# A change to a kernel

A Trainium2 kernel in Tile for eight cores. Each change is traced through the code before it is run; then its result is given, and at the end why.

## The inputs

From the reference program:

~~~python
kernel_name = 'mk_conv_preact_d2_conv_nchw384_ac6828'
~~~

The reference program's inputs, by name, type and shape, before any split over the cores:

~~~text
x: bfloat16 [4, 384, 64, 64]
L0_conv_ln_w: bfloat16 [384]
L0_conv_ln_b: bfloat16 [384]
L0_conv_in_proj_w: bfloat16 [1536, 384]
L0_conv_conv_w: bfloat16 [768, 1, 4]
L0_conv_conv_b: bfloat16 [768]
L0_conv_x_proj_w: bfloat16 [56, 768]
L0_conv_dt_w: bfloat16 [768, 24]
L0_conv_dt_b: bfloat16 [768]
L0_conv_A_log: bfloat16 [768, 16]
L0_conv_D: bfloat16 [768]
L0_conv_out_proj_w: bfloat16 [384, 768]
L1_conv_qkv_w: bfloat16 [1152, 384]
L1_conv_proj_w: bfloat16 [384, 384]
L1_conv_proj_b: bfloat16 [384]
~~~

## The kernel

This version passes the check below.

~~~python
from concourse import mybir
import concourse.bass as bass
from concourse.masks import make_identity
from concourse.libnrt import PhysicalAddress, get_dma_mask_from_physical, logical_to_physical_core_id
from concourse.mybir import AluOpType as Op, ActivationFunctionType as AF
BF, F16, F32 = mybir.dt.bfloat16, mybir.dt.float16, mybir.dt.float32
T = 512
NCH = 8
HALF = T // 2
GROUPS = [list(range(8))]
def input_shard_spec():
    return {
        "x": (("core_a", "core_b"), None, None, None),
        "L0_conv_dt_w": ("hbm", None),
        "L0_conv_dt_b": ("hbm",),
        "L0_conv_A_log": ("hbm", None),
        "L0_conv_D": ("hbm",),
    }
def kernel(tc, ins, outs):
    nc = tc.nc
    v, s, g, pe, sy = nc.vector, nc.scalar, nc.gpsimd, nc.tensor, nc.sync
    out = outs[0]
    xin = ins["x"]
    x_cl = xin[0].rearrange("c h w -> c (h w)")
    pid = sy.partition_id()
    half = pid % 2
    out_scr = nc.dram_tensor("out_scr", [4, 8, 128, 3, T], BF)
    c_scr = nc.dram_tensor("c_scr", [NCH, 16, T], F16)
    def csl(ap):
        return ap
    import contextlib
    es = contextlib.ExitStack()
    const = es.enter_context(tc.sbuf_pool(name="const", bufs=1))
    idb = const.tile([128, 128], BF, name="idb")
    idh = const.tile([128, 128], F16, name="idh")
    make_identity(nc, idb[:])
    make_identity(nc, idh[:])
    ones_h = const.tile([128, 128], F16, name="ones_h")
    g.memset(ones_h[:], 1.0)
    ones_f = const.tile([128, 128], F32, name="ones_f")
    g.memset(ones_f[:], 1.0)
    mh = const.tile([128, 1], F32, name="mh")
    g.memset(mh[:], -0.5)
    ind = const.tile([128, 3, 32], F32, name="ind")
    indT = const.tile([32, 3, 128], F32, name="indT")
    g.memset(ind[:], 1.0 / 12.0)
    g.memset(indT[:], 1.0)
    for i in range(3):
        g.affine_select(out=ind[:, i], in_=ind[:, i], compare_op=Op.is_ge, fill=0.0, base=128 * i, pattern=[[-12, 32]], channel_multiplier=1)
        g.affine_select(out=ind[:, i], in_=ind[:, i], compare_op=Op.is_ge, fill=0.0, base=11 - 128 * i, pattern=[[12, 32]], channel_multiplier=-1)
        g.affine_select(out=indT[:, i], in_=indT[:, i], compare_op=Op.is_ge, fill=0.0, base=128 * i, pattern=[[1, 128]], channel_multiplier=-12)
        g.affine_select(out=indT[:, i], in_=indT[:, i], compare_op=Op.is_ge, fill=0.0, base=11 - 128 * i, pattern=[[-1, 128]], channel_multiplier=12)
    x2 = const.tile([128, 3, NCH, HALF], F32, name="x2")
    yr_d = [nc.dram_tensor(f"yr{c}", [2, 128, 3, HALF], BF) for c in range(NCH)]
    st1 = const.tile([128, 3, NCH, 2], F32, name="st1")
    str_ = const.tile([128, 2, 6], F32, name="str_")
    opT = const.tile([128, 6, 384], BF, name="opT")
    qkT = const.tile([128, 3, 8, 2, 64], BF, name="qkT")
    vT = const.tile([128, 3, 384], BF, name="vT")
    pjT = const.tile([128, 3, 384], BF, name="pjT")
    pjb = const.tile([128, 3], F32, name="pjb")
    mamba = es.enter_context(contextlib.ExitStack())
    mc = mamba.enter_context(tc.sbuf_pool(name="mc", bufs=1))
    win = mc.tile([128, 3, 1152], F16, name="win")
    wbias = mc.tile([128, 9], F32, name="wbias")
    xpT = mc.tile([128, 6, 64], BF, name="xpT")
    dtT = mc.tile([24, 384], BF, name="dtT")
    cdg = mc.tile([128, 24, 128], BF, name="cdg")
    ddg = mc.tile([128, 3, 128], BF, name="ddg")
    cb = mc.tile([128, 6], F32, name="cb")
    dtb = mc.tile([128, 3], F32, name="dtb")
    Aneg = mc.tile([128, 3, 16], F32, name="Aneg")
    srep = mc.tile([128, 3, 128], F16, name="srep")
    gnp = mc.tile([128, 3, 3], F32, name="gnp")
    b0 = mc.tile([128, 1], F32, name="b0")
    halo = mc.tile([128, 6, 3], F16, name="halo")
    v.memset(halo[:], 0.0)
    carry = [mc.tile([128, 16], F32, name=f"carry{i}") for i in range(3)]
    with tc.sbuf_pool(name="ld", bufs=1) as ld, tc.psum_pool(name="ps0", bufs=2) as ps0:
        xk = ld.tile([128, 3, 4096], BF, name="xk")
        for q in range(4):
            for i in range(3):
                (sy if i != 1 else g).dma_start(out=xk[:, i, q * 1024:(q + 1) * 1024], in_=x_cl[i * 128:(i + 1) * 128, q * 1024:(q + 1) * 1024])
        wn = ld.tile([128, 9, 384], BF, name="wn")
        inw = ins["L0_conv_in_proj_w"]
        def rows3(dst, src):
            sy.dma_start(out=dst, in_=src.rearrange("(i p) c -> p i c", p=128))
        rows3(wn[:, 0:3], inw[bass.ds(half * 384, 384), :])
        rows3(wn[:, 3:6], inw[bass.ds(384 - half * 384, 384), :])
        rows3(wn[:, 6:9], inw[bass.ds(768 + half * 384, 384), :])
        xpn = ld.tile([56, 768], BF, name="xpn")
        xpw = ins["L0_conv_x_proj_w"]
        sy.dma_start(out=xpn[:, 0:384], in_=xpw[:, bass.ds(half * 384, 384)])
        sy.dma_start(out=xpn[:, 384:768], in_=xpw[:, bass.ds(384 - half * 384, 384)])
        dtn = ld.tile([128, 3, 24], BF, name="dtn")
        rows3(dtn[:], ins["L0_conv_dt_w"][:, :])
        smalls = ld.tile([128, 64], BF, name="smalls")
        cwn = ld.tile([128, 6, 4], BF, name="cwn")
        cw = ins["L0_conv_conv_w"].rearrange("d o k -> d (o k)")
        rows3(cwn[:, 0:3], cw[bass.ds(half * 384, 384), :])
        rows3(cwn[:, 3:6], cw[bass.ds(384 - half * 384, 384), :])
        def col(dst, src):
            sy.dma_start(out=dst, in_=src.rearrange("(i p) -> p i", p=128))
        cbv = ins["L0_conv_conv_b"]
        col(smalls[:, 0:3], cbv[bass.ds(half * 384, 384)])
        col(smalls[:, 3:6], cbv[bass.ds(384 - half * 384, 384)])
        col(smalls[:, 6:9], ins["L0_conv_dt_b"][:])
        col(smalls[:, 9:12], ins["L0_conv_D"][:])
        col(smalls[:, 12:15], ins["L0_conv_ln_w"][:])
        col(smalls[:, 15:18], ins["L0_conv_ln_b"][:])
        col(smalls[:, 18:21], ins["L1_conv_proj_b"][:])
        aln = ld.tile([128, 3, 16], BF, name="aln")
        rows3(aln[:], ins["L0_conv_A_log"][:, :])
        opn = ld.tile([128, 3, 768], BF, name="opn")
        rows3(opn[:], ins["L0_conv_out_proj_w"][:, :])
        qkn = ld.tile([128, 9, 384], BF, name="qkn")
        rows3(qkn[:], ins["L1_conv_qkv_w"][:, :])
        pjn = ld.tile([128, 3, 384], BF, name="pjn")
        rows3(pjn[:], ins["L1_conv_proj_w"][:, :])
        sm = ld.tile([128, 21], F32, name="sm")
        v.tensor_copy(sm[:], smalls[:, 0:21])
        v.tensor_copy(cb[:], smalls[:, 0:6])
        v.tensor_copy(dtb[:], smalls[:, 6:9])
        v.tensor_copy(pjb[:], smalls[:, 18:21])
        s.activation(Aneg[:], aln[:], AF.Exp)
        v.tensor_scalar(Aneg[:], Aneg[:], -1.0, None, Op.mult)
        wT = ld.tile([128, 3, 1152], BF, name="wT")
        for k in range(3):
            for j in range(3):
                pt = ps0.tile([128, 512], BF, name="pt")
                for q in range(3):
                    pe.transpose(pt[:, q * 128:(q + 1) * 128], wn[:, 3 * j + q, k * 128:(k + 1) * 128], idb[:])
                s.copy(wT[:, k, j * 384:(j + 1) * 384], pt[:, 0:384])
        lnrep = ld.tile([128, 3, 128], BF, name="lnrep")
        for k in range(3):
            v.tensor_scalar(lnrep[:, k], ones_h[:], sm[:, 12 + k:13 + k], None, Op.mult)
        meanb = ld.tile([128, 1152], F32, name="meanb")
        for j in range(3):
            pm = ps0.tile([128, 512], F32, name="pm")
            for k in range(3):
                pe.matmul(pm[:, 0:384], lnrep[:, k], wT[:, k, j * 384:(j + 1) * 384], start=(k == 0), stop=(k == 2))
            s.mul(meanb[:, j * 384:(j + 1) * 384], pm[:, 0:384], 1.0 / 384.0)
        wc = ld.tile([128, 3, 1152], F32, name="wc")
        for k in range(3):
            v.scalar_tensor_tensor(wc[:, k], wT[:, k], sm[:, 12 + k:13 + k], meanb[:], Op.mult, Op.subtract)
        pb = ps0.tile([128, 512], F32, name="pm")
        for j in range(9):
            for k in range(3):
                pe.matmul(pb[:, j:j + 1], wT[:, k, j * 128:(j + 1) * 128], smalls[:, 15 + k:16 + k], start=(k == 0), stop=(k == 2))
        v.tensor_copy(wbias[:], pb[:, 0:9])
        mv = ld.tile([128, 3, 2], F32, name="mv")
        for i in range(3):
            if i < 2:
                bs = ld.tile([128, 8, 6], F32, name=f"bs{i}")
                for q in range(8):
                    v.bn_stats(bs[:, q], xk[:, i, q * 512:(q + 1) * 512])
                v.bn_aggr(mv[:, i], bs[:].rearrange("p a b -> p (a b)"))
                msq = ld.tile([128, 1], F32, name=f"msq{i}")
                v.tensor_tensor(msq[:], mv[:, i, 0:1], mv[:, i, 0:1], Op.mult)
                v.tensor_tensor(mv[:, i, 1:2], mv[:, i, 1:2], msq[:], Op.add)
            else:
                junk = ld.tile([128, 1024], BF, name="junk")
                acc = ld.tile([128, 4, 2], F32, name="acc")
                for q in range(4):
                    s.activation(junk[:], xk[:, i, q * 1024:(q + 1) * 1024], AF.Copy, accum_out=acc[:, q, 0:1])
                    s.activation(junk[:], xk[:, i, q * 1024:(q + 1) * 1024], AF.Square, accum_out=acc[:, q, 1:2])
                v.tensor_reduce(out=mv[:, i], in_=acc[:].rearrange("p a b -> p b a"), axis=mybir.AxisListType.X, op=Op.add)
                v.tensor_scalar(mv[:, i], mv[:, i], 1.0 / 4096.0, None, Op.mult)
        def group_params(stat_list, dst, tagp):
            pg = ps0.tile([128, 512], F32, name="pm")
            for n, (i, ap) in enumerate(stat_list):
                pe.matmul(pg[0:32, 0:2], ind[:, i], ap, start=(n == 0), stop=(n == len(stat_list) - 1))
            gs = ld.tile([32, 4], F32, name=f"gs{tagp}")
            v.tensor_copy(gs[:, 0:2], pg[0:32, 0:2])
            v.tensor_tensor(gs[:, 2:3], gs[:, 0:1], gs[:, 0:1], Op.mult)
            v.tensor_tensor(gs[:, 1:2], gs[:, 1:2], gs[:, 2:3], Op.subtract)
            v.tensor_scalar(gs[:, 1:2], gs[:, 1:2], 1e-5, None, Op.add)
            g.tensor_tensor(gs[:, 1:2], gs[:, 1:2], mh[0:32, 0:1], Op.pow)
            v.scalar_tensor_tensor(gs[:, 2:3], gs[:, 0:1], -1.0, gs[:, 1:2], Op.mult, Op.mult)
            pg2 = ps0.tile([128, 512], F32, name="pm")
            for i in range(3):
                pe.matmul(pg2[:, 4 * i:4 * i + 3], indT[:, i], gs[:, 0:3], start=True, stop=True)
            v.tensor_copy(dst[:], pg2[:, 0:12].rearrange("p (i f) -> p i f", f=4)[:, :, 0:3])
        group_params([(i, mv[:, i]) for i in range(3)], gnp, "a")
        for k in range(3):
            v.tensor_scalar(win[:, k], wc[:, k], gnp[:, k, 1:2], None, Op.mult)
            v.tensor_scalar(srep[:, k], ones_h[:], gnp[:, k, 1:2], None, Op.mult)
        pb0 = ps0.tile([128, 512], F32, name="pm")
        for k in range(3):
            pe.matmul(pb0[:, 0:1], ones_f[:], gnp[:, k, 2:3], start=(k == 0), stop=(k == 2))
        v.tensor_scalar(b0[:], pb0[:, 0:1], 1.0 / 384.0, None, Op.mult)
        pt = ps0.tile([128, 512], BF, name="pt")
        for k in range(6):
            pe.transpose(pt[:, k * 64:k * 64 + 56], xpn[:, k * 128:(k + 1) * 128], idb[0:56, 0:56])
        v.memset(xpT[:], 0.0)
        ptv = pt[:, 0:384].rearrange("p (k e) -> p k e", e=64)
        v.tensor_copy(xpT[:, :, 0:24], ptv[:, :, 0:24])
        v.tensor_copy(xpT[:, :, 48:64], ptv[:, :, 24:40])
        v.tensor_copy(xpT[:, :, 32:48], ptv[:, :, 40:56])
        pt = ps0.tile([128, 512], BF, name="pt")
        for i in range(3):
            pe.transpose(pt[0:24, i * 128:(i + 1) * 128], dtn[:, i], idb[:])
        v.tensor_copy(dtT[:], pt[0:24, 0:384])
        g.tensor_tensor(cdg[:], idb[:].unsqueeze(1).to_broadcast([128, 24, 128]), cwn[:].rearrange("p j k -> p (j k)").unsqueeze(2).to_broadcast([128, 24, 128]), Op.mult)
        g.tensor_tensor(ddg[:], idb[:].unsqueeze(1).to_broadcast([128, 3, 128]), smalls[:, 9:12].unsqueeze(2).to_broadcast([128, 3, 128]), Op.mult)
        def later_weights():
            for k in range(6):
                pt = ps0.tile([128, 512], BF, name="pt")
                for o in range(3):
                    pe.transpose(pt[:, o * 128:(o + 1) * 128], opn[:, o, k * 128:(k + 1) * 128], idb[:])
                s.copy(opT[:, k], pt[:, 0:384])
            g.memset(qkT[:], 0.0)
            for k in range(3):
                for sec in range(3):
                    pt = ps0.tile([128, 512], BF, name="pt")
                    for o in range(3):
                        pe.transpose(pt[:, o * 128:(o + 1) * 128], qkn[:, 3 * sec + o, k * 128:(k + 1) * 128], idb[:])
                    if sec < 2:
                        s.copy(qkT[:, k, 4 * sec:4 * sec + 4, :, 0:48], pt[:, 0:384].rearrange("p (a b d) -> p a b d", a=4, b=2))
                    else:
                        s.copy(vT[:, k], pt[:, 0:384])
                pt = ps0.tile([128, 512], BF, name="pt")
                for o in range(3):
                    pe.transpose(pt[:, o * 128:(o + 1) * 128], pjn[:, o, k * 128:(k + 1) * 128], idb[:])
                s.copy(pjT[:, k], pt[:, 0:384])
        later_weights()
    wk = mamba.enter_context(tc.sbuf_pool(name="wk", bufs=2))
    psb = mamba.enter_context(tc.psum_pool(name="psb", bufs=3))
    psy = mamba.enter_context(tc.psum_pool(name="psy", bufs=2))
    psp = mamba.enter_context(tc.psum_pool(name="psp", bufs=3))
    for i in range(3):
        g.memset(carry[i][:], 0.0)
    cc = es.enter_context(tc.collective(
        replica_groups=GROUPS, shared_outs=[t[:] for t in yr_d] + [str_[:], out_scr[:]], sems=NCH + 1 + 4))
    SEM_ST = NCH
    SEM_OUT = NCH + 1
    def arms():
        for arm in tc.SwitchCoreId([mybir.EngineType.Pool], n=128):
            rank = arm.logical % 8
            base = arm.logical - rank
            def dst(r):
                phys = logical_to_physical_core_id(base + r, 0)
                pa = PhysicalAddress.from_phys(phys)
                return dict(pid=pa.pnc, routing_id=pa.rid, dma_engine_mask=get_dma_mask_from_physical(int(arm), phys))
            yield rank, dst
    state = {}
    def prologue(c):
        xc_in = wk.tile([128, 3, T], BF, name="xin")
        sy.dma_start(out=xc_in[:], in_=x_cl[:, c * T:(c + 1) * T].rearrange("(i p) t -> p i t", p=128))
        sq = wk.tile([128, 3, T], F16, name="scr", bufs=2)
        for k in range(3):
            s.activation(sq[:, k], xc_in[:, k], AF.Square, scale=gnp[:, k, 1:2], bias=gnp[:, k, 2:3])
        p1 = psp.tile([128, 4, 2], F32, name="pp")
        for tb in range(4):
            for k in range(3):
                pe.matmul(p1[:, tb, 0:1], xc_in[:, k, tb * 128:(tb + 1) * 128], srep[:, k, 0:1], start=(k == 0), stop=(k == 2))
            for k in range(3):
                pe.matmul(p1[:, tb, 1:2], sq[:, k, tb * 128:(tb + 1) * 128], ones_h[:, 0:1], start=(k == 0), stop=(k == 2))
        ls = wk.tile([128, 3, 4], F32, name="ls")
        v.tensor_scalar(ls[:, 0], p1[:, :, 0], 1.0 / 384.0, b0[:], Op.mult, Op.add)
        v.tensor_tensor(ls[:, 0], ls[:, 0], ls[:, 0], Op.mult)
        v.scalar_tensor_tensor(ls[:, 1], p1[:, :, 1], 1.0 / 384.0, ls[:, 0], Op.mult, Op.subtract)
        v.tensor_scalar(ls[:, 1], ls[:, 1], 1e-5, None, Op.add)
        g.tensor_tensor(ls[:, 2], ls[:, 1], mh[:].to_broadcast([128, 4]), Op.pow)
        rp = wk.tile([128, 2, 4, 2], F16, name="rp")
        rb = ls[:, 2].unsqueeze(2).to_broadcast([128, 4, 2])
        v.tensor_copy(rp[:, 0], rb)
        v.tensor_tensor(rp[:, 1], rb, rp[:, 0], Op.subtract)
        rdg = wk.tile([128, 8, 128], F16, name="rdg", bufs=1)
        v.tensor_tensor(
            rdg[:].rearrange("p n (a b) -> p n a b", b=2),
            idh[:].rearrange("p (a b) -> p a b", b=2).unsqueeze(1).to_broadcast([128, 8, 64, 2]),
            rp[:].rearrange("p e n b -> p (e n) b").unsqueeze(2).to_broadcast([128, 8, 64, 2]), Op.mult)
        rr = psp.tile([128, T], F32, name="pp")
        for tb in range(4):
            for e in range(2):
                pe.matmul(rr[:, tb * 128:(tb + 1) * 128], ones_h[:], rdg[:, 4 * e + tb], start=(e == 0), stop=(e == 1))
        xr = wk.tile([128, 3, T], F16, name="scr", bufs=2)
        for k in range(3):
            v.scalar_tensor_tensor(xr[:, k], xc_in[:, k], gnp[:, k, 0:1], rr[:], Op.subtract, Op.mult)
        xb = wk.tile([128, 6, T + 4], F16, name="xb", bufs=1)
        v.tensor_copy(xb[:, :, 0:3], halo[:])
        xco = wk.tile([128, 3, T], F16, name="xco")
        xcx = wk.tile([128, 3, T], F16, name="xcx", bufs=1)
        xc = [xco[:, k] for k in range(3)] + [xcx[:, k] for k in range(3)]
        sz = wk.tile([128, 3, T], F16, name="sz")
        for j in range(6):
            pp = psp.tile([128, T], F32, name="pp")
            for k in range(3):
                pe.matmul(pp[:], win[:, k, j * 128:(j + 1) * 128], xr[:, k], start=(k == 0), stop=(k == 2))
            s.activation(xb[:, j, 3:T + 3], pp[:], AF.Identity, bias=wbias[:, j:j + 1])
        v.tensor_copy(halo[:], xb[:, :, T:T + 3])
        for j in range(6):
            pp = psp.tile([128, T], F32, name="pp")
            for k in range(4):
                pe.matmul(pp[:], cdg[:, j * 4 + k], xb[:, j, k:k + T], start=(k == 0), stop=(k == 3))
            s.activation(xc[j], pp[:], AF.Silu, bias=cb[:, j:j + 1])
        for j in range(3):
            pp = psp.tile([128, T], F32, name="pp")
            for k in range(3):
                pe.matmul(pp[:], win[:, k, (6 + j) * 128:(7 + j) * 128], xr[:, k], start=(k == 0), stop=(k == 2))
            s.activation(sz[:, j], pp[:], AF.Silu, bias=wbias[:, 6 + j:7 + j])
        pp = psp.tile([128, T], F32, name="pp")
        for k in range(6):
            pe.matmul(pp[0:48], xpT[:, k, 0:48], xc[k], start=(k == 0), stop=(k == 5))
        dtr = wk.tile([24, T], F16, name="dtr")
        v.tensor_copy(dtr[:], pp[0:24])
        crow = wk.tile([48, T], F16, name="crow")
        s.copy(crow[32:48], pp[32:48])
        sy.dma_start(out=c_scr[c], in_=crow[32:48])
        Cb = []
        for ng in range(4):
            t_ = wk.tile([128, 4, T], F16, name=f"Cb{ng}", bufs=1)
            sy.dma_start(out=t_[:], in_=c_scr[c, 4 * ng:4 * ng + 4].unsqueeze(0).to_broadcast([128, 4, T]))
            Cb.append(t_)
        pp = psp.tile([128, T], F32, name="pp")
        for tb in range(4):
            for k in range(6):
                pe.matmul(pp[:, tb * 16:tb * 16 + 16], xc[k][:, tb * 128:(tb + 1) * 128], xpT[:, k, 48:64], start=(k == 0), stop=(k == 5))
        bt = wk.tile([128, 4, 16, 2], F16, name="bt")
        for tb in range(4):
            v.tensor_copy(bt[:, :, tb * 4:tb * 4 + 4], pp[:, tb * 16:tb * 16 + 16].rearrange("p (a n) -> p a n", a=4).unsqueeze(3).to_broadcast([128, 4, 4, 2]))
        dt = wk.tile([128, 3, T], F32, name="dt")
        for j in range(3):
            pp = psp.tile([128, T], F32, name="pp")
            pe.matmul(pp[:], dtT[:, j * 128:(j + 1) * 128], dtr[:], start=True, stop=True)
            s.activation(dt[:, j], pp[:], AF.Softplus, bias=dtb[:, j:j + 1])
        u = wk.tile([128, 3, T], BF, name="scr", bufs=2)
        g.tensor_tensor(u[:], dt[:], xco[:], Op.mult)
        uT = wk.tile([128, 4, 384], BF, name="uT")
        for h in range(2):
            pt = psp.tile([128, 2, 384], BF, name="pp")
            for q in range(2):
                for j in range(3):
                    tb = 2 * h + q
                    pe.transpose(pt[:, q, j * 128:(j + 1) * 128], u[:, j, tb * 128:(tb + 1) * 128], idb[:])
            s.copy(uT[:, 2 * h:2 * h + 2], pt[:])
        dg = []
        for ng in range(4):
            t_ = wk.tile([128, 16, 128], F16, name=f"dg{ng}", bufs=1)
            v.tensor_tensor(
                t_[:].rearrange("p n (a b) -> p n a b", b=2),
                idh[:].rearrange("p (a b) -> p a b", b=2).unsqueeze(1).to_broadcast([128, 16, 64, 2]),
                bt[:, ng].unsqueeze(2).to_broadcast([128, 16, 64, 2]), Op.mult)
            dg.append(t_)
        return dict(xc=xco, sz=sz, Cb=Cb, dt=dt, uT=uT, dg=dg)
    def scan(c, P, mid):
        yh = wk.tile([128, 2, 3, HALF], BF, name="yh")
        for i in range(3):
            if i == 1:
                mid()
            py = psy.tile([128, T], F32, name="py")
            pe.matmul(py[:], ddg[:, i], P["xc"][:, i], start=True, stop=False)
            for ng in range(4):
                h = wk.tile([128, 4, T], BF, name="h", bufs=3)
                for q in range(4):
                    n = ng * 4 + q
                    pb = psb.tile([128, T], F32, name="pb")
                    for tb in range(4):
                        pe.matmul(pb[:, tb * 128:(tb + 1) * 128], P["uT"][:, tb, i * 128:(i + 1) * 128], P["dg"][ng][:, tb * 4 + q], start=True, stop=True)
                    a = wk.tile([128, T], F32, name="a", bufs=6)
                    s.activation(a[:], P["dt"][:, i], AF.Exp, scale=Aneg[:, i, n:n + 1])
                    v.tensor_tensor_scan(h[:, q], a[:], pb[:], carry[i][:, n:n + 1], Op.mult, Op.add)
                g.tensor_copy(carry[i][:, ng * 4:ng * 4 + 4], h[:, :, T - 1])
                hc = wk.tile([128, 4, T], BF, name="hc", bufs=2)
                g.tensor_tensor(hc[:], h[:], P["Cb"][ng][:], Op.mult)
                for q in range(4):
                    pe.matmul(py[:], idb[:], hc[:, q], start=False, stop=(ng == 3 and q == 3))
            v.tensor_tensor(yh[:, :, i], py[:].rearrange("p (h t) -> p h t", h=2), P["sz"][:, i].rearrange("p (h t) -> p h t", h=2), Op.mult)
        for rank, dst in arms():
            b, gg = rank // 2, rank % 2
            for o in range(2):
                cc.remote_dma(yr_d[c][gg], yh[:, o], remote_sem=cc.sems[c], **dst(2 * b + o))
        cc.wait_inc(cc.sems[c], 32, acquire=[yr_d[c][:]])
    def outproj(c):
        yr = wk.tile([128, 2, 3, HALF], BF, name="yr", bufs=1)
        sy.dma_start(out=yr[:], in_=yr_d[c][:].rearrange("g p i t -> p g i t"))
        xo = wk.tile([128, 3, HALF], BF, name="xo", bufs=1)
        sy.dma_start(out=xo[:], in_=x_cl[:, c * T:(c + 1) * T][:, bass.ds(half * HALF, HALF)].rearrange("(i p) t -> p i t", p=128))
        for o in range(3):
            pp = psp.tile([128, T], F32, name="pp")
            for k in range(6):
                pe.matmul(pp[:, 0:HALF], opT[:, k, o * 128:(o + 1) * 128], yr[:, k // 3, k % 3], start=(k == 0), stop=(k == 5))
            v.scalar_tensor_tensor(x2[:, o, c], pp[:, 0:HALF], 1.0, xo[:, o], Op.mult, Op.add, accum_out=st1[:, o, c, 0:1])
            jk = wk.tile([128, HALF], BF, name="jk")
            s.activation(jk[:], x2[:, o, c], AF.Square, accum_out=st1[:, o, c, 1:2])
    P = prologue(0)
    for c in range(NCH):
        nxt = {}
        def mid():
            if c + 1 < NCH:
                nxt["p"] = prologue(c + 1)
            if c >= 1:
                outproj(c - 1)
        scan(c, P, mid)
        P = nxt.get("p")
    outproj(NCH - 1)
    mamba.close()
    tp = es.enter_context(tc.sbuf_pool(name="tp", bufs=2))
    t1 = es.enter_context(tc.sbuf_pool(name="t1", bufs=1))
    pq = es.enter_context(tc.psum_pool(name="pq", bufs=2))
    st2 = t1.tile([128, 6], F32, name="st2")
    v.tensor_reduce(out=st2[:].rearrange("p (i f) -> p i f", f=2), in_=st1[:].rearrange("p i c f -> p i f c"), axis=mybir.AxisListType.X, op=Op.add)
    for rank, dst in arms():
        b, gg = rank // 2, rank % 2
        for o in range(2):
            cc.remote_dma(str_[:, gg], st2[:], remote_sem=cc.sems[SEM_ST], **dst(2 * b + o))
    cc.wait_inc(cc.sems[SEM_ST], 32, acquire=[str_[:]])
    pg = pq.tile([128, 512], F32, name="pa")
    for n in range(6):
        i, gg = n // 2, n % 2
        pe.matmul(pg[0:32, 0:2], ind[:, i], str_[:, gg, 2 * i:2 * i + 2], start=(n == 0), stop=(n == 5))
    gs = t1.tile([32, 4], F32, name="gs")
    v.tensor_scalar(gs[:, 0:2], pg[0:32, 0:2], 1.0 / 4096.0, None, Op.mult)
    v.tensor_tensor(gs[:, 2:3], gs[:, 0:1], gs[:, 0:1], Op.mult)
    v.tensor_tensor(gs[:, 1:2], gs[:, 1:2], gs[:, 2:3], Op.subtract)
    v.tensor_scalar(gs[:, 1:2], gs[:, 1:2], 1e-5, None, Op.add)
    g.tensor_tensor(gs[:, 1:2], gs[:, 1:2], mh[0:32, 0:1], Op.pow)
    v.scalar_tensor_tensor(gs[:, 2:3], gs[:, 0:1], -1.0, gs[:, 1:2], Op.mult, Op.mult)
    pg2 = pq.tile([128, 512], F32, name="pa")
    for i in range(3):
        pe.matmul(pg2[:, 4 * i:4 * i + 3], indT[:, i], gs[:, 0:3], start=True, stop=True)
    gn2 = t1.tile([128, 3, 3], F32, name="gn2")
    v.tensor_copy(gn2[:], pg2[:, 0:12].rearrange("p (i f) -> p i f", f=4)[:, :, 0:3])
    x2n = t1.tile([128, 3, 4, T], F16, name="x2n")
    scale = 48 ** -0.5
    for pc in range(4):
        for k in range(3):
            v.tensor_scalar(x2n[:, k, pc].rearrange("p (a t) -> p a t", a=2), x2[:, k, 2 * pc:2 * pc + 2], gn2[:, k, 0:1], gn2[:, k, 1:2], Op.subtract, Op.mult)
        qk = tp.tile([128, 8, T], F16, name="qk")
        for m in range(8):
            pp = pq.tile([128, 512], F32, name="pa")
            for k in range(3):
                pe.matmul(pp[:], qkT[:, k, m].rearrange("p a b -> p (a b)"), x2n[:, k, pc], start=(k == 0), stop=(k == 2))
            (s.copy if m % 2 == 0 else v.tensor_copy)(qk[:, m], pp[:])
        on = tp.tile([128, 3, T], F16, name="on")
        for tt in range(4):
            tsl = slice(tt * 128, (tt + 1) * 128)
            pv = pq.tile([128, 512], F32, name="pa")
            for k in range(3):
                pe.matmul(pv[:, 0:384], x2n[:, k, pc, tsl], vT[:, k], start=(k == 0), stop=(k == 2))
            va = tp.tile([128, 8, 48], F16, name="va")
            s.copy(va[:].rearrange("p a b -> p (a b)"), pv[:, 0:384])
            mx = tp.tile([128, 2, 4], F32, name="mx")
            sc = tp.tile([128, 2, 4, 64], F32, name="sc")
            for par in range(2):
                ps = pq.tile([128, 4, 64], F32, name=f"psc{par}")
                r0 = par * 64
                for a in range(4):
                    for e in range(2):
                        cs = slice(tt * 128 + e * 64, tt * 128 + e * 64 + 64)
                        pe.matmul(ps[e * 64:(e + 1) * 64, a], qk[r0:r0 + 48, a, cs], qk[r0:r0 + 48, 4 + a, cs], start=True, stop=True)
                v.tensor_reduce(out=mx[:, par], in_=ps[:], axis=mybir.AxisListType.X, op=Op.max)
                v.tensor_tensor(sc[:, par], ps[:], mx[:, par].unsqueeze(2).to_broadcast([128, 4, 64]), Op.subtract)
            pr = tp.tile([128, 2, 4, 64], F16, name="pr")
            s.activation(pr[:], sc[:], AF.Exp, scale=scale)
            sums = tp.tile([128, 2, 4], F32, name="sums")
            v.tensor_reduce(out=sums[:], in_=pr[:], axis=mybir.AxisListType.X, op=Op.add)
            v.reciprocal(sums[:], sums[:])
            ptp = pq.tile([128, 2, 2, 128], F16, name="pa")
            for par in range(2):
                for ah in range(2):
                    pe.transpose(ptp[:, par, ah], pr[:, par, 2 * ah:2 * ah + 2].rearrange("p a b -> p (a b)"), idh[:])
            pT = tp.tile([128, 2, 2, 2, 64], F16, name="pT")
            for e in range(2):
                for hh in range(2):
                    (v.tensor_copy if hh == 0 else s.copy)(pT[e * 64:(e + 1) * 64, :, :, hh], ptp[hh * 64:(hh + 1) * 64, :, :, e * 64:(e + 1) * 64])
            ob = tp.tile([128, 8, 48], F16, name="ob")
            for e in range(2):
                po = pq.tile([128, 8, 48], F32, name=f"psc{e}")
                rs = slice(e * 64, (e + 1) * 64)
                for par in range(2):
                    for a in range(4):
                        pe.matmul(po[rs, 2 * a + par], pT[rs, par, a // 2, a % 2], va[rs, 2 * a + par], start=True, stop=True)
                v.tensor_tensor(ob[rs].rearrange("p (a b) d -> p a b d", b=2), po[rs].rearrange("p (a b) d -> p a b d", b=2), sums[rs].rearrange("p b a -> p a b").unsqueeze(3).to_broadcast([64, 4, 2, 48]), Op.mult)
            pot = pq.tile([128, 3, 128], F16, name="pa")
            obf = ob[:].rearrange("p a b -> p (a b)")
            for k in range(3):
                pe.transpose(pot[:, k], obf[:, k * 128:(k + 1) * 128], idh[:])
            s.copy(on[:, :, tsl], pot[:])
        ot = tp.tile([128, 3, T], BF, name="ot")
        for o in range(3):
            pp = pq.tile([128, 512], F32, name="pa")
            for k in range(3):
                pe.matmul(pp[:], pjT[:, k, o * 128:(o + 1) * 128], on[:, k], start=(k == 0), stop=(k == 2))
            v.scalar_tensor_tensor(ot[:, o], pp[:], pjb[:, o:o + 1], x2[:, o, 2 * pc:2 * pc + 2].rearrange("p a t -> p (a t)"), Op.add, Op.add)
        inc = cc.remote_dma_broadcast_einops(out_scr[pc], ot[:], remote_sem=cc.sems[SEM_OUT + pc], repeat="R p i t -> S R p i t")
        cc.wait_inc(cc.sems[SEM_OUT + pc], inc, acquire=[out_scr[pc]])
        for b in range(4):
            ov = out[b].rearrange("(i p) h w -> p i (h w)", p=128).rearrange("p i (c h t) -> p i c h t", c=NCH, h=2)
            for gg in range(2):
                for i in range(3):
                    (sy if gg == 0 else nc.scalar).dma_start(
                        out=ov[:, i, 2 * pc:2 * pc + 2, gg],
                        in_=out_scr[pc, 2 * b + gg, :, i].rearrange("p (c t) -> p c t", c=2))
    es.close()
~~~

## The check

Each version is built for the chip and then run in the instruction-level simulator with its race detector on. The run must end, and the outputs must be finite and agree with the reference within bounds. A version can fail by a data race, a semaphore race, a deadlock, NaN or inf, wrong values, a read of memory that it has not written, or a refusal by the build. The simulator fills memory that was never written with NaN and refuses most reads of bytes that still belong to an earlier tile. Tile gives a tile its slot at its first write; tiles of one tag take their slots in the order in which the code first writes them, while other ready work may be reordered; a deadlock over slots is found when the kernel is built. The race detector takes semaphore waits and drains, with what follows from them, as order. Queue order serves between TensorE's matmuls and transposes, except in the row-tile case below; on another engine it does not order a compute instruction's write after an earlier compute instruction's read, whatever the distance. It also counts as data races, when nothing orders them, two engines on one PSUM bank and 32-partition quadrant, reads included; two matmuls from different row tiles of one tiling mode into one bank and quadrant; and two Pool instructions in which different Q7 cores both read or both write the same 16 partitions, the cores being counted from each operand's start partition. A wait on an engine's compute instruction covers its earlier compute instructions. Most reads of SBUF or PSUM bytes last written under another tensor's name are refused, padding included.

## Change 1, to the kernel above

~~~diff
--- before.py
+++ after.py
@@ -243,25 +243,36 @@
                 pa = PhysicalAddress.from_phys(phys)
                 return dict(pid=pa.pnc, routing_id=pa.rid, dma_engine_mask=get_dma_mask_from_physical(int(arm), phys))
             yield rank, dst
-    state = {}
-    def prologue(c):
-        xc_in = wk.tile([128, 3, T], BF, name="xin")
-        sy.dma_start(out=xc_in[:], in_=x_cl[:, c * T:(c + 1) * T].rearrange("(i p) t -> p i t", p=128))
+    ENG = mybir.EngineType
+    NA = 4
+    NB = 2
+    def prologue(c, R):
+        xin = wk.tile([128, 3, T], BF, name="xin")
+        sy.dma_start(out=xin[:], in_=x_cl[:, c * T:(c + 1) * T].rearrange("(i p) t -> p i t", p=128))
+        yield
+        yield
         sq = wk.tile([128, 3, T], F16, name="scr", bufs=2)
         for k in range(3):
-            s.activation(sq[:, k], xc_in[:, k], AF.Square, scale=gnp[:, k, 1:2], bias=gnp[:, k, 2:3])
+            s.activation(sq[:, k], xin[:, k], AF.Square, scale=gnp[:, k, 1:2], bias=gnp[:, k, 2:3])
+            yield
+        yield
         p1 = psp.tile([128, 4, 2], F32, name="pp")
         for tb in range(4):
             for k in range(3):
-                pe.matmul(p1[:, tb, 0:1], xc_in[:, k, tb * 128:(tb + 1) * 128], srep[:, k, 0:1], start=(k == 0), stop=(k == 2))
+                pe.matmul(p1[:, tb, 0:1], xin[:, k, tb * 128:(tb + 1) * 128], srep[:, k, 0:1], start=(k == 0), stop=(k == 2))
             for k in range(3):
                 pe.matmul(p1[:, tb, 1:2], sq[:, k, tb * 128:(tb + 1) * 128], ones_h[:, 0:1], start=(k == 0), stop=(k == 2))
+            if tb % 2:
+                yield
+        yield
         ls = wk.tile([128, 3, 4], F32, name="ls")
         v.tensor_scalar(ls[:, 0], p1[:, :, 0], 1.0 / 384.0, b0[:], Op.mult, Op.add)
         v.tensor_tensor(ls[:, 0], ls[:, 0], ls[:, 0], Op.mult)
         v.scalar_tensor_tensor(ls[:, 1], p1[:, :, 1], 1.0 / 384.0, ls[:, 0], Op.mult, Op.subtract)
         v.tensor_scalar(ls[:, 1], ls[:, 1], 1e-5, None, Op.add)
         g.tensor_tensor(ls[:, 2], ls[:, 1], mh[:].to_broadcast([128, 4]), Op.pow)
+        for _ in range(5):
+            yield
         rp = wk.tile([128, 2, 4, 2], F16, name="rp")
         rb = ls[:, 2].unsqueeze(2).to_broadcast([128, 4, 2])
         v.tensor_copy(rp[:, 0], rb)
@@ -271,41 +282,49 @@
             rdg[:].rearrange("p n (a b) -> p n a b", b=2),
             idh[:].rearrange("p (a b) -> p a b", b=2).unsqueeze(1).to_broadcast([128, 8, 64, 2]),
             rp[:].rearrange("p e n b -> p (e n) b").unsqueeze(2).to_broadcast([128, 8, 64, 2]), Op.mult)
+        yield
         rr = psp.tile([128, T], F32, name="pp")
         for tb in range(4):
             for e in range(2):
                 pe.matmul(rr[:, tb * 128:(tb + 1) * 128], ones_h[:], rdg[:, 4 * e + tb], start=(e == 0), stop=(e == 1))
+        yield
         xr = wk.tile([128, 3, T], F16, name="scr", bufs=2)
         for k in range(3):
-            v.scalar_tensor_tensor(xr[:, k], xc_in[:, k], gnp[:, k, 0:1], rr[:], Op.subtract, Op.mult)
+            v.scalar_tensor_tensor(xr[:, k], xin[:, k], gnp[:, k, 0:1], rr[:], Op.subtract, Op.mult)
+            yield
         xb = wk.tile([128, 6, T + 4], F16, name="xb", bufs=1)
-        v.tensor_copy(xb[:, :, 0:3], halo[:])
+        g.tensor_copy(xb[:, :, 0:3], halo[:])
+        for j in range(6):
+            pp = psp.tile([128, T], F32, name="pp")
+            for k in range(3):
+                pe.matmul(pp[:], win[:, k, j * 128:(j + 1) * 128], xr[:, k], start=(k == 0), stop=(k == 2))
+            s.activation(xb[:, j, 3:T + 3], pp[:], AF.Identity, bias=wbias[:, j:j + 1])
+            yield
+        g.tensor_copy(halo[:], xb[:, :, T:T + 3])
         xco = wk.tile([128, 3, T], F16, name="xco")
         xcx = wk.tile([128, 3, T], F16, name="xcx", bufs=1)
         xc = [xco[:, k] for k in range(3)] + [xcx[:, k] for k in range(3)]
         sz = wk.tile([128, 3, T], F16, name="sz")
-        for j in range(6):
-            pp = psp.tile([128, T], F32, name="pp")
-            for k in range(3):
-                pe.matmul(pp[:], win[:, k, j * 128:(j + 1) * 128], xr[:, k], start=(k == 0), stop=(k == 2))
-            s.activation(xb[:, j, 3:T + 3], pp[:], AF.Identity, bias=wbias[:, j:j + 1])
-        v.tensor_copy(halo[:], xb[:, :, T:T + 3])
+        R["hold"] = True
         for j in range(6):
             pp = psp.tile([128, T], F32, name="pp")
             for k in range(4):
                 pe.matmul(pp[:], cdg[:, j * 4 + k], xb[:, j, k:k + T], start=(k == 0), stop=(k == 3))
             s.activation(xc[j], pp[:], AF.Silu, bias=cb[:, j:j + 1])
+            yield
         for j in range(3):
             pp = psp.tile([128, T], F32, name="pp")
             for k in range(3):
                 pe.matmul(pp[:], win[:, k, (6 + j) * 128:(7 + j) * 128], xr[:, k], start=(k == 0), stop=(k == 2))
             s.activation(sz[:, j], pp[:], AF.Silu, bias=wbias[:, 6 + j:7 + j])
+            yield
+        R["hold"] = False
         pp = psp.tile([128, T], F32, name="pp")
         for k in range(6):
             pe.matmul(pp[0:48], xpT[:, k, 0:48], xc[k], start=(k == 0), stop=(k == 5))
-        dtr = wk.tile([24, T], F16, name="dtr")
-        v.tensor_copy(dtr[:], pp[0:24])
-        crow = wk.tile([48, T], F16, name="crow")
+        dtr = wk.tile([24, T], F16, name="dtr", bufs=1)
+        s.copy(dtr[:], pp[0:24])
+        crow = wk.tile([48, T], F16, name="crow", bufs=1)
         s.copy(crow[32:48], pp[32:48])
         sy.dma_start(out=c_scr[c], in_=crow[32:48])
         Cb = []
@@ -313,20 +332,31 @@
             t_ = wk.tile([128, 4, T], F16, name=f"Cb{ng}", bufs=1)
             sy.dma_start(out=t_[:], in_=c_scr[c, 4 * ng:4 * ng + 4].unsqueeze(0).to_broadcast([128, 4, T]))
             Cb.append(t_)
+        yield
+        dt = wk.tile([128, 3, T], F32, name="dt")
+        R["hold"] = True
+        for j in range(3):
+            pp = psp.tile([128, T], F32, name="pp")
+            pe.matmul(pp[:], dtT[:, j * 128:(j + 1) * 128], dtr[:], start=True, stop=True)
+            s.activation(dt[:, j], pp[:], AF.Softplus, bias=dtb[:, j:j + 1])
+        R["hold"] = False
+        R["dt"] = dt
+        yield
         pp = psp.tile([128, T], F32, name="pp")
         for tb in range(4):
             for k in range(6):
                 pe.matmul(pp[:, tb * 16:tb * 16 + 16], xc[k][:, tb * 128:(tb + 1) * 128], xpT[:, k, 48:64], start=(k == 0), stop=(k == 5))
+            if tb % 2:
+                yield
         bt = wk.tile([128, 4, 16, 2], F16, name="bt")
         for tb in range(4):
             v.tensor_copy(bt[:, :, tb * 4:tb * 4 + 4], pp[:, tb * 16:tb * 16 + 16].rearrange("p (a n) -> p a n", a=4).unsqueeze(3).to_broadcast([128, 4, 4, 2]))
-        dt = wk.tile([128, 3, T], F32, name="dt")
+        R.update(xc=xco, sz=sz, Cb=Cb, bt=bt, dg=[None] * 4)
+        u = wk.tile([128, 3, T], BF, name="scr", bufs=2)
         for j in range(3):
-            pp = psp.tile([128, T], F32, name="pp")
-            pe.matmul(pp[:], dtT[:, j * 128:(j + 1) * 128], dtr[:], start=True, stop=True)
-            s.activation(dt[:, j], pp[:], AF.Softplus, bias=dtb[:, j:j + 1])
-        u = wk.tile([128, 3, T], BF, name="scr", bufs=2)
-        g.tensor_tensor(u[:], dt[:], xco[:], Op.mult)
+            g.tensor_tensor(u[:, j], dt[:, j], xco[:, j], Op.mult)
+        for _ in range(5):
+            yield
         uT = wk.tile([128, 4, 384], BF, name="uT")
         for h in range(2):
             pt = psp.tile([128, 2, 384], BF, name="pp")
@@ -335,66 +365,136 @@
                     tb = 2 * h + q
                     pe.transpose(pt[:, q, j * 128:(j + 1) * 128], u[:, j, tb * 128:(tb + 1) * 128], idb[:])
             s.copy(uT[:, 2 * h:2 * h + 2], pt[:])
-        dg = []
-        for ng in range(4):
-            t_ = wk.tile([128, 16, 128], F16, name=f"dg{ng}", bufs=1)
-            v.tensor_tensor(
-                t_[:].rearrange("p n (a b) -> p n a b", b=2),
-                idh[:].rearrange("p (a b) -> p a b", b=2).unsqueeze(1).to_broadcast([128, 16, 64, 2]),
-                bt[:, ng].unsqueeze(2).to_broadcast([128, 16, 64, 2]), Op.mult)
-            dg.append(t_)
-        return dict(xc=xco, sz=sz, Cb=Cb, dt=dt, uT=uT, dg=dg)
-    def scan(c, P, mid):
-        yh = wk.tile([128, 2, 3, HALF], BF, name="yh")
-        for i in range(3):
-            if i == 1:
-                mid()
-            py = psy.tile([128, T], F32, name="py")
-            pe.matmul(py[:], ddg[:, i], P["xc"][:, i], start=True, stop=False)
-            for ng in range(4):
-                h = wk.tile([128, 4, T], BF, name="h", bufs=3)
-                for q in range(4):
-                    n = ng * 4 + q
-                    pb = psb.tile([128, T], F32, name="pb")
-                    for tb in range(4):
-                        pe.matmul(pb[:, tb * 128:(tb + 1) * 128], P["uT"][:, tb, i * 128:(i + 1) * 128], P["dg"][ng][:, tb * 4 + q], start=True, stop=True)
-                    a = wk.tile([128, T], F32, name="a", bufs=6)
-                    s.activation(a[:], P["dt"][:, i], AF.Exp, scale=Aneg[:, i, n:n + 1])
-                    v.tensor_tensor_scan(h[:, q], a[:], pb[:], carry[i][:, n:n + 1], Op.mult, Op.add)
-                g.tensor_copy(carry[i][:, ng * 4:ng * 4 + 4], h[:, :, T - 1])
-                hc = wk.tile([128, 4, T], BF, name="hc", bufs=2)
-                g.tensor_tensor(hc[:], h[:], P["Cb"][ng][:], Op.mult)
-                for q in range(4):
-                    pe.matmul(py[:], idb[:], hc[:, q], start=False, stop=(ng == 3 and q == 3))
-            v.tensor_tensor(yh[:, :, i], py[:].rearrange("p (h t) -> p h t", h=2), P["sz"][:, i].rearrange("p (h t) -> p h t", h=2), Op.mult)
+            yield
+        R["uT"] = uT
+    def build_dg(R, ng):
+        t_ = wk.tile([128, 16, 128], F16, name=f"dg{ng}", bufs=1)
+        v.tensor_tensor(
+            t_[:].rearrange("p n (a b) -> p n a b", b=2),
+            idh[:].rearrange("p (a b) -> p a b", b=2).unsqueeze(1).to_broadcast([128, 16, 64, 2]),
+            R["bt"][:, ng].unsqueeze(2).to_broadcast([128, 16, 64, 2]), Op.mult)
+        R["dg"][ng] = t_
+    def outproj(c):
+        yr = wk.tile([128, 2, 3, HALF], BF, name="yr", bufs=1)
+        sy.dma_start(out=yr[:], in_=yr_d[c][:].rearrange("g p i t -> p g i t"))
+        xo = wk.tile([128, 3, HALF], BF, name="xo", bufs=1)
+        sy.dma_start(out=xo[:], in_=x_cl[:, c * T:(c + 1) * T][:, bass.ds(half * HALF, HALF)].rearrange("(i p) t -> p i t", p=128))
+        for _ in range(4):
+            yield
+        for o in range(3):
+            pp = psp.tile([128, T], F32, name="pp")
+            for k in range(6):
+                pe.matmul(pp[:, 0:HALF], opT[:, k, o * 128:(o + 1) * 128], yr[:, k // 3, k % 3], start=(k == 0), stop=(k == 5))
+            yield
+            v.scalar_tensor_tensor(x2[:, o, c], pp[:, 0:HALF], 1.0, xo[:, o], Op.mult, Op.add, accum_out=st1[:, o, c, 0:1])
+            yield
+            jk = wk.tile([128, HALF], BF, name="jk")
+            s.activation(jk[:], x2[:, o, c], AF.Square, accum_out=st1[:, o, c, 1:2])
+            yield
+    def send_y(c, yh):
         for rank, dst in arms():
             b, gg = rank // 2, rank % 2
             for o in range(2):
                 cc.remote_dma(yr_d[c][gg], yh[:, o], remote_sem=cc.sems[c], **dst(2 * b + o))
         cc.wait_inc(cc.sems[c], 32, acquire=[yr_d[c][:]])
-    def outproj(c):
-        yr = wk.tile([128, 2, 3, HALF], BF, name="yr", bufs=1)
-        sy.dma_start(out=yr[:], in_=yr_d[c][:].rearrange("g p i t -> p g i t"))
-        xo = wk.tile([128, 3, HALF], BF, name="xo", bufs=1)
-        sy.dma_start(out=xo[:], in_=x_cl[:, c * T:(c + 1) * T][:, bass.ds(half * HALF, HALF)].rearrange("(i p) t -> p i t", p=128))
-        for o in range(3):
-            pp = psp.tile([128, T], F32, name="pp")
-            for k in range(6):
-                pe.matmul(pp[:, 0:HALF], opT[:, k, o * 128:(o + 1) * 128], yr[:, k // 3, k % 3], start=(k == 0), stop=(k == 5))
-            v.scalar_tensor_tensor(x2[:, o, c], pp[:, 0:HALF], 1.0, xo[:, o], Op.mult, Op.add, accum_out=st1[:, o, c, 0:1])
-            jk = wk.tile([128, HALF], BF, name="jk")
-            s.activation(jk[:], x2[:, o, c], AF.Square, accum_out=st1[:, o, c, 1:2])
-    P = prologue(0)
-    for c in range(NCH):
-        nxt = {}
-        def mid():
-            if c + 1 < NCH:
-                nxt["p"] = prologue(c + 1)
-            if c >= 1:
-                outproj(c - 1)
-        scan(c, P, mid)
-        P = nxt.get("p")
-    outproj(NCH - 1)
+    steps = [(c, i, n) for c in range(NCH) for i in range(3) for n in range(16)]
+    NS = len(steps)
+    Rs = [dict(hold=False) for _ in range(NCH)]
+    abuf, bbuf, hbuf, hcb, pyb, yhb = {}, {}, {}, {}, {}, {}
+    def emit_a(t):
+        c, i, n = steps[t]
+        a = wk.tile([128, T], F32, name="a", bufs=11)
+        s.activation(a[:], Rs[c]["dt"][:, i], AF.Exp, scale=Aneg[:, i, n:n + 1])
+        abuf[t] = a
+    def emit_b(t):
+        c, i, n = steps[t]
+        R = Rs[c]
+        pb = psb.tile([128, T], F32, name="pb")
+        for tb in range(4):
+            pe.matmul(pb[:, tb * 128:(tb + 1) * 128], R["uT"][:, tb, i * 128:(i + 1) * 128], R["dg"][n // 4][:, tb * 4 + n % 4], start=True, stop=True)
+        bbuf[t] = pb
+    def emit_scan(t):
+        c, i, n = steps[t]
+        if n % 4 == 0:
+            hbuf[t // 4] = wk.tile([128, 4, T], BF, name="h", bufs=3)
+        h = hbuf[t // 4]
+        v.tensor_tensor_scan(h[:, n % 4], abuf.pop(t)[:], bbuf.pop(t)[:], carry[i][:, n:n + 1], Op.mult, Op.add)
+        if n % 4 == 3:
+            ng = n // 4
+            hc = wk.tile([128, 4, T], BF, name="hc", bufs=3)
+            g.tensor_copy(carry[i][:, ng * 4:ng * 4 + 4], h[:, :, T - 1])
+            g.tensor_tensor(hc[:], h[:], Rs[c]["Cb"][ng][:], Op.mult)
+            hcb[t // 4] = hc
+    def emit_y(grp):
+        c, i, n = steps[4 * grp]
+        if n == 0:
+            pyb[c, i] = psy.tile([128, T], F32, name="py")
+            pe.matmul(pyb[c, i][:], ddg[:, i], Rs[c]["xc"][:, i], start=True, stop=False)
+        hc = hcb.pop(grp)
+        for q in range(4):
+            pe.matmul(pyb[c, i][:], idb[:], hc[:, q], start=False, stop=(n == 12 and q == 3))
+    def emit_yh(c, i):
+        if i == 0:
+            yhb[c] = wk.tile([128, 2, 3, HALF], BF, name="yh")
+        v.tensor_tensor(yhb[c][:, :, i], pyb.pop((c, i))[:].rearrange("p (h t) -> p h t", h=2), Rs[c]["sz"][:, i].rearrange("p (h t) -> p h t", h=2), Op.mult)
+        if i == 2:
+            send_y(c, yhb.pop(c))
+    with tc.manual_schedule(engines={ENG.PE, ENG.DVE, ENG.Activation, ENG.Pool}):
+        for _ in prologue(0, Rs[0]):
+            pass
+        for ng in range(4):
+            build_dg(Rs[0], ng)
+        ta = tb_ = 0
+        bgs = []
+        pend = []
+        YLAG = 7
+        def advance(twice):
+            for bg in list(bgs):
+                for _ in range(2 if twice else 1):
+                    try:
+                        next(bg)
+                    except StopIteration:
+                        bgs.remove(bg)
+                        break
+        for t in range(NS + 16):
+            if t < NS:
+                c, i, n = steps[t]
+                k = t % 48
+                if k == 0 and c + 1 < NCH:
+                    bgs.append(prologue(c + 1, Rs[c + 1]))
+                if k == 24 and c >= 1:
+                    bgs.append(outproj(c - 1))
+                if i == 2 and n in (6, 10, 14) and c + 1 < NCH:
+                    pend.append((c + 1, (n - 6) // 4))
+                if i == 0 and n == 1 and c > 0:
+                    pend.append((c, 3))
+                while pend and "bt" in Rs[pend[0][0]]:
+                    pc_, ng_ = pend.pop(0)
+                    build_dg(Rs[pc_], ng_)
+                hold = c + 1 < NCH and Rs[c + 1]["hold"]
+                emitted = 0
+                while ta < NS and (ta <= t or (not hold and emitted < 2 and ta <= t + 9 and "dt" in Rs[steps[ta][0]])):
+                    emit_a(ta)
+                    ta += 1
+                    emitted += 1
+                while tb_ < NS and (tb_ <= t or (tb_ <= t + NB and "uT" in Rs[steps[tb_][0]] and Rs[steps[tb_][0]]["dg"][steps[tb_][2] // 4] is not None)):
+                    emit_b(tb_)
+                    tb_ += 1
+                emit_scan(t)
+                advance(k % 2 == 0 and not hold)
+            u_ = t - YLAG
+            if u_ >= 0 and u_ % 4 == 3 and u_ < NS:
+                emit_y(u_ // 4)
+            u_ = t - YLAG - 3
+            if u_ >= 0 and u_ % 16 == 15 and u_ < NS:
+                emit_yh(steps[u_][0], steps[u_][1])
+        for bg in bgs:
+            for _ in bg:
+                pass
+        for _ in outproj(NCH - 2):
+            pass
+        for _ in outproj(NCH - 1):
+            pass
     mamba.close()
     tp = es.enter_context(tc.sbuf_pool(name="tp", bufs=2))
     t1 = es.enter_context(tc.sbuf_pool(name="t1", bufs=1))
@@ -484,13 +584,15 @@
             for k in range(3):
                 pe.matmul(pp[:], pjT[:, k, o * 128:(o + 1) * 128], on[:, k], start=(k == 0), stop=(k == 2))
             v.scalar_tensor_tensor(ot[:, o], pp[:], pjb[:, o:o + 1], x2[:, o, 2 * pc:2 * pc + 2].rearrange("p a t -> p (a t)"), Op.add, Op.add)
-        inc = cc.remote_dma_broadcast_einops(out_scr[pc], ot[:], remote_sem=cc.sems[SEM_OUT + pc], repeat="R p i t -> S R p i t")
-        cc.wait_inc(cc.sems[SEM_OUT + pc], inc, acquire=[out_scr[pc]])
+        for rank, dst in arms():
+            cc.remote_dma(out_scr[pc, rank], ot[:], remote_sem=cc.sems[SEM_OUT + pc], **dst(0))
+            if rank == 0:
+                cc.wait_inc(cc.sems[SEM_OUT + pc], 96, acquire=[out_scr[pc]])
         for b in range(4):
             ov = out[b].rearrange("(i p) h w -> p i (h w)", p=128).rearrange("p i (c h t) -> p i c h t", c=NCH, h=2)
             for gg in range(2):
                 for i in range(3):
-                    (sy if gg == 0 else nc.scalar).dma_start(
+                    sy.dma_start(
                         out=ov[:, i, 2 * pc:2 * pc + 2, gg],
                         in_=out_scr[pc, 2 * b + gg, :, i].rearrange("p (c t) -> p c t", c=2))
     es.close()
~~~

### Trace

1. Hunks, in order.
 - Prologue becomes a generator `prologue(c, R)`. The halo copies move to Pool, the `dtr` copy moves to ScalarE, and `dtr` and `crow` go to one slot. `dt` moves ahead of the B projection, and `u` is split by j.
 - `build_dg`, `outproj` and `send_y` become pieces. `scan` becomes `emit_a`, `emit_b`, `emit_scan`, `emit_y` and `emit_yh`. Tag `a` goes from 6 to 11 slots and `hc` from 2 to 3.
 - A `manual_schedule` over PE, DVE, Activation and Pool drives 384 steps plus 16.
 - The output broadcast becomes a send to `dst(0)`, with a wait for 96 on rank 0 only. All output DMAs go to `sy`.

2. Does SBUF hold the growth? Bytes per partition:
 - const: x2 24576, opT 4608, qkT 6144, vT and pjT 4608, indT 1536, identities and ones 1280, rest about 700. Total about 43456.
 - mc: win 6912, cdg 6144, xpT, dtT, ddg and srep 3072, rest about 670. Total about 16800.
 - wk: xin 6144, scr 6144, ls and rp 192, rdg 2048, xb 6192, xco 6144, xcx 3072, sz 6144, dtr and crow 2048, Cb 16384, bt 512, dt 12288, uT 6144, dg 16384, yh 6144, h 12288, hc 12288, a 22528, yr 3072, xo 1536, jk 1024. Total 148720.
 - The sum is 208976. The Trainium skill's SBUF page gives about 208 KiB usable, 212992 bytes, so about 4016 bytes remain. PSUM stays 3+2+3 = 8 banks.

3. When do the prologue segments run? An even k advances twice, an odd k once. Segment 26 (halo save, `R["hold"] = True`, first Silu) runs at k=16. Single advances follow to segment 35 (Cb DMAs) at k=25. Segments 36 and 37 run at k=26, 38 at k=27, 39 (`bt`) at k=28, and 46 sets `R["uT"]` at k=32. The first `pend` for the next chunk is at i=2, n=6, k=38, so `bt` exists by then.

4. Can the in-order engines lock over `a`, `pb`, `h`, `hc` or `py`? `a` for t+9 reuses the slot of t-2, already scanned. `pb` for t+2 reuses t-1's. `h` of group g+3 starts at 4g+12, while its reader `hc` is emitted at 4g+3. `hc` of g+3 comes at 4g+15 and `emit_y(g)` at 4g+10. `py` for the next i first appears at s+10 (s its first step), and the preceding `emit_yh` is at s+9. Two `py` slots suffice. Each release precedes its waiter in code order.

5. Can the three `pp` slots lock, given that dt takes three in one segment? That is segment 36 at k=26. `outproj(c-1)` is appended at k=24 and advances 1, 2, then 3 and 4 at k=26; its first `pp` is segment 5 at k=27. So no outproj bank is open when dt takes three. Later, at k=31 and 32, one outproj bank overlaps only the uT tiles. `rr` is live for four segments, during k=10 to 12, when no outproj runs.

6. The single-slot tags. `dg0` of c+1 is written at n=6 of i=2, after every read of n 0..3 has been emitted; `dg1` at 10, `dg2` at 14, and `dg3` at n=1 of the next chunk, after reads 12..15. `emit_b` is gated on `dg[...] is not None`, and n=12 is reached after n=1. `Cb` of c+1 is requested at k=25 and waits for Pool's `hc` at up to k=47. In code order, outproj's `yr` and `xo` come earlier, at k=24, and `xin` at the next k=0. Nothing that chunk c needs stands behind the blocked DMAs.

7. Two-slot tags. `sz` of c+1 needs `sz` of c-1, last read by `emit_yh` at k=9; its first write is segment 32, at k=22. `dt`, `uT`, `xco` and `bt` of c-1 are past their last reads at those points. `scr` rotates sq, xr, u, each read before the next but one.

8. Are the moved operands legal? `g.tensor_copy(xb[:, :, 0:3], halo[:])` and the save touch SBUF only, starting at partition 0, so each Q7 core keeps its partitions. `s.copy(dtr[:], pp[0:24])` reads PSUM on ScalarE, as does the `crow` copy. The first use of `halo` follows its memset.

9. Is the tail complete? At c=7, k=24 `outproj(6)` is appended, and after the loop `outproj(NCH - 2)` runs again, so chunk 6 is done twice. Does `st1` double? `st1` has no memset and chunk 0 passes with one write, so `accum_out` overwrites. `x2` is pp + xo, not in place. The repeat gives the same bytes. The last `emit_yh` is at t=NS+9, inside NS+16, so `send_y(7)` precedes `outproj(7)`.

10. `send_y` keeps the earlier protocol: two senders per core and a wait for 32, both sends before the wait. No rank waits for a chunk's arrivals before sending that chunk.

11. Is 96 the full count for the output? Eight ranks each send one `ot` to core 0 on `SEM_OUT + pc`. The pair exchange earns 16 per sender, which would suggest 128. However, each send carries `dma_engine_mask=get_dma_mask_from_physical(int(arm), phys)`, so the count may depend on the route. The exchanges above stay within a core pair and show only the near case. Four cores on core 0's die at 16 and four across at 8 make exactly 64+32 = 96. The removed code took its count from `inc`, whose value is not printed. The Trainium skill does not give the masked count. If it were 16 everywhere, the reads of `out_scr[pc]` could overtake two senders. This stays open.

12. What do ranks 1 to 7 read? `dst(0)` writes only core 0's `out_scr`, yet every core runs the `sy.dma_start` into `out`. On the others those DRAM bytes are unwritten, so their `out` copies hold whatever lies there. No compute uses them. Whether the check looks at more than core 0's output is not in the printed lines. On core 0, the wait's `acquire=[out_scr[pc]]` stands before the output DMAs, and all eight slots are written by ranks 0 to 7.

13. Reuse of `ot` (two slots) is held by the remote DMA's local completion, tracked as for `yh`. Moving the second half of the output DMAs to `sy` changes only the issuer.

14. Weighing. The rescheduled scan closes on slots, order and values; space is tight but fits. The riskiest new access is the read of `out_scr[pc]` after `cc.wait_inc(cc.sems[SEM_OUT + pc], 96, ...)` on rank 0 only. It is sound if cross-die sends count half and core 0 supplies the output. The count 96 fits the two-die layout, and no printed line contradicts it. The leading risk is the unwritten copy on the other ranks, then a short count as a race. The forecast leans towards a pass, with real doubt.

Verdict before the run: it passes the check (chance of passing: 60 in 100).

### Result

The version produced NaN or inf.

~~~text
concourse.bass_interp.WorkerFailure: Worker process crashed during simulation: 2 (exit code 1), 7 (exit code 1), 8 (exit code 1)
Worker 2 raised bass_rust.NonfiniteError: out_scr has 65536 nan elements, 100%
(The other workers' errors are in this exception's `raised`, and on stderr.)
~~~

## Trying a fix

Step 12 found it. `dst(0)` fills only core 0's `out_scr`, while every core's `sy.dma_start` reads it; the 65536 NaN elements are one [128, T] slice, 128 × 512. The broadcast supplies all eight copies, with its own count `inc`, and avoids step 11's unproven 96.

~~~diff
--- before.py
+++ after.py
@@ -585,8 +585,6 @@
                 pe.matmul(pp[:], pjT[:, k, o * 128:(o + 1) * 128], on[:, k], start=(k == 0), stop=(k == 2))
             v.scalar_tensor_tensor(ot[:, o], pp[:], pjb[:, o:o + 1], x2[:, o, 2 * pc:2 * pc + 2].rearrange("p a t -> p (a t)"), Op.add, Op.add)
-        for rank, dst in arms():
-            cc.remote_dma(out_scr[pc, rank], ot[:], remote_sem=cc.sems[SEM_OUT + pc], **dst(0))
-            if rank == 0:
-                cc.wait_inc(cc.sems[SEM_OUT + pc], 96, acquire=[out_scr[pc]])
+        inc = cc.remote_dma_broadcast_einops(out_scr[pc], ot[:], remote_sem=cc.sems[SEM_OUT + pc], repeat="R p i t -> S R p i t")
+        cc.wait_inc(cc.sems[SEM_OUT + pc], inc, acquire=[out_scr[pc]])
         for b in range(4):
             ov = out[b].rearrange("(i p) h w -> p i (h w)", p=128).rearrange("p i (c h t) -> p i c h t", c=NCH, h=2)
~~~

Every core now receives all eight slots of `out_scr[pc]`, and its reads wait for the count that the broadcast returns, as in the passing kernel. The new scan schedule, the repeated `outproj(6)` and the output DMAs all on `sy` stay. No memory is added. The remaining risk is wrong values in the rescheduled part that the NaN stopped the run from showing. Chance of passing: 82 in 100.

The patched version passed the check.

The run confirms that with every core's `out_scr[pc]` filled the version passes; the patched version was not run on a chip. The patch cures the fault and gives up the change's send to core 0 alone. The unguarded output DMAs are the other place to mend, were that send kept. The rescheduled scan and the `sy` hunk stay and passed together; the 96 was removed and is not proven.

## Why change 1 failed

The check's rule decides: never-written memory holds NaN, and a plain DMA read of it as a float fails. `cc.wait_inc` executes nothing, and the join pads the arms without it up to the count announced for rank 0, so the other cores' reads go ahead. Before the change `remote_dma_broadcast_einops` filled `out_scr[pc]` on every core.

On a chip the other cores would copy stale bytes into their own `out`, which nothing printed computes with, so only the checker objects.

The trace in hindsight. Step 12 found the place: on the others "those DRAM bytes are unwritten". It then set it aside with "No compute uses them" and asked only whether the check compares more than core 0's output. That assumed a plain DMA may move unwritten bytes unnoticed. The printed check forbids it, whatever becomes of the result. The send to one core beside an unguarded read settled this before the run, on every schedule. Step 14 called it the leading risk and still leaned to a pass.

Step 11 guessed a split of 16 and 8 per sender to reach 96; no printed line gives the counts per sender. The patched version takes its count from `inc` again, so its pass says nothing of 96, and the short-count race that step 11 left open stays open. The segment numbers in steps 3 and 5 recount correctly.

To carry over. When a broadcast becomes a send to one core, check every later read of the destination on the other cores: under this check even a plain DMA copy of never-written DRAM, read as a float, fails, though its result is unused.
